# A change to a kernel

A Trainium2 kernel in raw Bass. Each change is traced through the code before it is run; then its result is given, and at the end why.

## The inputs

The reference program's inputs, by name, type and shape:

~~~text
L0_attn_x: float32 [4, 512, 128]
L0_attn_norm1_w: float32 [128]
L0_attn_norm2_w: float32 [128]
L0_attn_in_proj_w: float32 [640, 128]
L0_attn_out_proj_w: float32 [128, 128]
L0_attn_fc_w: float32 [512, 128]
L0_attn_proj_w: float32 [128, 512]
L0_ffn_w_up: float32 [512, 128]
L0_ffn_w_down: float32 [128, 512]
L1_attn_q_heads: float32 [128, 128]
L1_attn_k_heads: float32 [128, 128]
L1_attn_v_heads: float32 [128, 128]
L1_attn_output_proj: float32 [128, 128]
L1_ffn_router_w: float32 [128, 8]
L1_ffn_w1: float32 [8, 128, 512]
L1_ffn_b1: float32 [8, 512]
L1_ffn_w2: float32 [8, 512, 128]
L1_ffn_b2: float32 [8, 128]
L1_ffn_sw1: float32 [128, 512]
L1_ffn_sb1: float32 [512]
L1_ffn_sw2: float32 [512, 128]
L1_ffn_sb2: float32 [128]
L2_attn_W_qkv: float32 [128, 384]
L2_attn_b_qkv: float32 [384]
L2_attn_W_proj: float32 [128, 128]
L2_attn_b_proj: float32 [128]
L2_ffn_Win: float32 [128, 64]
L2_ffn_bin_: float32 [64]
L2_ffn_W1: float32 [64, 16]
L2_ffn_b1: float32 [64, 16]
L2_ffn_W2: float32 [64, 16]
L2_ffn_b2: float32 [64]
L2_ffn_Wout: float32 [64, 128]
L2_ffn_bout: float32 [128]
L3_attn_w_qkv: float32 [128, 384]
L3_attn_w_out: float32 [128, 128]
L3_attn_b_out: float32 [128]
L3_attn_void_q: float32 [1, 16, 1, 8]
L3_attn_void_k: float32 [1, 16, 1, 8]
L3_attn_void_v: float32 [1, 16, 1, 8]
L3_attn_attention_trace: float32 [16, 1, 1]
L3_attn_temperature_factor: float32 [16, 1, 1]
L3_ffn_ln_gamma: float32 [128]
L3_ffn_ln_beta: float32 [128]
L3_ffn_router_w: float32 [8, 128]
L3_ffn_gate_up_w: float32 [8, 512, 128]
L3_ffn_down_w: float32 [8, 128, 256]
~~~

## The kernel

This version passes the check below. Parts that the changes do not touch are left out, as marked.

~~~python
from contextlib import ExitStack
import numpy as np
import concourse.bass as bass
from concourse import mybir
F32 = mybir.dt.float32
BF16 = mybir.dt.bfloat16
U32 = mybir.dt.uint32
ALU = mybir.AluOpType
ACT = mybir.ActivationFunctionType
AX = mybir.AxisListType
P = 128
D = 128
B, S = 4, 512
NT = B * S // P
CT = S // P
H, HD = 16, 8
G, R = 4, 4
# ... lines 18 to 26 left out
EPS32 = float(np.finfo(np.float32).eps)
NEG = -1.0e30
NCOMBO = 72
NLIN = 9
UNITS = B * G
NB = 4
NJ = 8
WHOLE = B
LEAD = 12
JOBS = 2 * CT * UNITS
def words(text):
    return text.split()
def numbered(name, n):
    return " ".join(f"{name}{i}" for i in range(n))
NORM_V = "{0}.bn {0}.mv {0}.ln"
NORM_G = "{0}.va {0}.rs"
PREP_V = "{0}.lo {0}.mid {0}.low {0}.v"
EXPERTS_A = " ".join(f"x{r}.xT x{r}.xT4 " + " ".join(f"x{r}.h{i}" for i in range(8)) for r in range(2))
# ... lines 45 to 58 stand in the diff
    "m.va m.rs m.va2 m.rs2 m.lva m.lrs t.va t.rt t.rs t.s2 t.s1 t.va2 t.rt2 t.rs2 t.lva t.lrs o1.lva o1.lrs",
    "x0.id x1.id cb.lva cb.lrs o2.xb o2.lva o2.lrs ch.xb ch.lva ch.lrs o3.xb o3.lva o3.lrs r3.lva r3.lrs e.lva e.lrs"]))
TENSOR_STEPS = words(" ".join([
    "m.tr m.k m.a m.g m.v m.q m.hm m.out m.tr2", numbered("m.f", 4), "m.pr t.tr", numbered("t.u", 4), "t.dn t.sum",
    "p1.tr p1.q p1.k p1.v o1.tr o1.out r1.tr r1.lg", numbered("sh.f", 4), "sh.out", EXPERTS_T, "p2.tr p2.q p2.k p2.v",
    "o2.tr o2.out ch.tr", numbered("ch.f", NJ), "ch.out p3.tr p3.q p3.k p3.v p3.vs o3.tr o3.out r3.tr r3.lg",
    " ".join(f"e{e}.sel e{e}.p0 e{e}.p2 e{e}.p1 e{e}.p3 e{e}.dn" for e in range(E))]))
PICK = "{0}max {0}eq {0}rank {0}best {0}pick"
# ... lines 67 to 89 stand in the diff
OUT1_GPSIMD, OUT1_GPSIMD_TURNS = words("rs"), "1032"
SHARED_TENSOR, SHARED_TENSOR_TURNS = words("f01 f2 f3 out"), "1201100102232333"
SHARED_SCALAR, SHARED_SCALAR_TURNS = words("h0 h1 h2 h3"), "1122001100223333"
SHARED_VECTOR, SHARED_VECTOR_TURNS = words("y"), "1023"
COMBINE_TENSOR, COMBINE_TENSOR_TURNS = words("tr qk v"), "003112031232"
COMBINE_SCALAR, COMBINE_SCALAR_TURNS = words("xT q k"), "000131123232"
# ... lines 96 to 105 left out
class Steps:
    def __init__(self, sem, engine, chunk_steps, whole_steps):
        self.sems = [sem(f"{engine}_chunk{c}") for c in range(B)] + [sem(f"{engine}_whole")]
# ... lines 109 to 111 left out
    def did(self, c, name):
        assert self.order[c][self.count[c]] == name, (c, name, self.order[c][self.count[c]])
        self.count[c] += 1
        return self.sems[c], 1
    def at(self, c, name):
        return self.sems[c], self.number[c][name]
# ... lines 118 to 120 left out
    at = [0] * B
# ... lines 122 to 126 left out
def build_program(nc, args, out):
    ctx = ExitStack()
    with ctx:
        def sb(name, shape, dt=F32):
            return ctx.enter_context(nc.sbuf_tensor(name, shape, dt))
        def sem(name):
            return ctx.enter_context(nc.semaphore(name))
        V = Steps(sem, "vector", VECTOR_STEPS, VECTOR_WHOLE)
        A = Steps(sem, "scalar", SCALAR_STEPS, SCALAR_WHOLE)
        PO = Steps(sem, "gpsimd", GPSIMD_STEPS, GPSIMD_WHOLE)
        T = Steps(sem, "tensor", TENSOR_STEPS, TENSOR_WHOLE)
        vec, act, pool, pe, sp = nc.vector, nc.scalar, nc.gpsimd, nc.tensor, nc.sync
        LANE = 8192
        arena = sb("arena", [P, B * LANE])
        X = sb("X", [P, NT, ROW])
        VPAD = sb("VPAD", [P, UNITS * CT * R * 32])
        W0 = sb("W0", [P, 3584])
        PS = ctx.enter_context(nc.psum_tensor("PS", [P, 8, 512], F32))
        def view(base, at, shape, dt=F32, parts=P):
            n = int(np.prod(shape)) * (2 if dt == BF16 else 4) // 4
            v = base[0:parts, at:at + n]
            if dt == BF16:
                v = v.bitcast(BF16)
            names = " ".join("abcd"[:len(shape)])
            return v.rearrange(f"p ({names}) -> p {names}", **{"abcd"[i]: shape[i] for i in range(len(shape))})
        def flat(t):
            return t.rearrange("p a b -> p (a b)")
# ... lines 154 to 182 left out
                self.ss, self.va, self.rs, self.ssp = (sb(f"{n}{c}", [P, CT]) for n in ("ss", "va", "rs", "ssp"))
                self.bn6, self.mv = sb(f"bn6_{c}", [P, CT, 6]), sb(f"mv{c}", [P, CT, 2])
                self.A, self.B = 2 * c, 2 * c + 1
        lanes = [Lane(c) for c in range(B)]
# ... lines 187 to 198 left out
        GU3 = view(VPAD, 0, [E, 512])
        DN3 = view(VPAD, 4096, [E, 2, D])
        w_in, w_out0, w_fc = view(W0, 0, [5 * D]), view(W0, 640, [D]), view(W0, 768, [512])
        w_pr, w_up, w_dn = view(W0, 1280, [4, D]), view(W0, 1792, [512]), view(W0, 2304, [4, D])
        win, wout, wout1 = view(W0, 0, [NJ * P]), view(W0, 1024, [NJ, D]), view(W0, 2048, [D], parts=64)
# ... lines 204 to 216 stand in the diff
        rank, slopes, qscale2 = sb("rank", [P, E]), sb("slopes", [P, H]), sb("qscale2", [P, 1])
        ones, onesb = sb("ones", [P, P]), sb("onesb", [P, P], BF16)
        half, mhalf, two, eps32 = (sb(n, [P, CT if n in ("half", "mhalf") else 1]) for n in ("half", "mhalf", "two", "eps32"))
# ... lines 220 to 226 stand in the diff
        LG, M1, M2, G2 = (sb(n, [P, NT, E]) for n in ("LG", "M1", "M2", "G2"))
        mk, mk2, slot, kept = (sb(n, [P, NT]) for n in ("mk", "mk2", "slot", "kept"))
        M1b, slot_row = sb("M1b", [P, NT, E], BF16), sb("slot_row", [P, E])
        scatter_to, token_rows = sb("scatter_to", [P, 2, NT], U32), sb("token_rows", [P, 2, NT])
        share = sb("share", [P, 2, NT])
# ... lines 232 to 247 left out
        fixed_rows = nc.dram_tensor("fixed_rows", (2, P - NCOMBO, 2, R, S), BF16, kind="Internal").ap()
        rows16 = nc.dram_tensor("rows16", (2, NLIN + 2, S), BF16, kind="Internal").ap()
# ... lines 250 to 256 stand in the diff
            sem(n) for n in ("zeroed", "cast16", "rows_in", "shared_in", "bias_in"))
        spilled = [sem(f"spilled{c}") for c in range(B)]
        max_in = [sem(f"max_in{s}") for s in range(NB)]
        score_in = [sem(f"score_in{s}") for s in range(NB)]
        image_rows, blank_rows = sem("image_rows"), sem("blank_rows")
        max_row = [sem(f"max_row{s}") for s in range(NB)]
        ring_filled, ring_free, scored, exped = (sem(n) for n in ("ring_filled", "ring_free", "scored", "exped"))
        valued, evacuated, max_high, max_low, inverted = (
            sem(n) for n in ("valued", "evacuated", "max_high", "max_low", "inverted"))
        void_low, void_max, void_sum, void_exp, void_part, void_added = (
            sem(n) for n in ("void_low", "void_max", "void_sum", "void_exp", "void_part", "void_added"))
        token_in = sem("token_in")
        scattered, gathered = [sem(f"scattered{n}") for n in range(3)], [sem(f"gathered{c}") for c in range(B)]
        expert_x, returned, expert_w = [sem(f"expert_x{k}") for k in range(B)], [sem(f"returned{k}") for k in range(B)], sem("expert_w")
        out_done = sem("out_done")
# ... lines 272 to 313 left out
        def sync_program():
            def load(s, dst, src):
                sp.dma_start(dst, src).then_inc(s, 16)
            def attention_loads(a, u):
                s, which = u % NB, 1 if ATT[a]["lin"] else 0
                c, heads = u // G, slice(u % G * R, u % G * R + R)
# ... lines 320 to 340 left out
            def constant_rows(a, c):
                if a == 0:
                    sp.wait_ge(*T.at(c, "t.sum"))
                else:
                    sp.wait_ge(scored, scores_of_unit(a - 1, UNITS - 1))
                    sp.wait_ge(*(T.at(c, "x1.o4") if a == 1 else T.at(c, "ch.out")))
# ... lines 347 to 360 left out
            def spills_and_first_loads(a, tag):
# ... lines 362 to 364 left out
                spills(1, tag, a)
                constant_rows(a, 1)
# ... lines 367 to 388 stand in the diff
                load(l1_in, wqkv1[:, i], args["L1_attn_" + n])
            load(l1_in, wo1[:], args["L1_attn_output_proj"])
            load(moe_in, rw1[:], args["L1_ffn_router_w"])
            load(moe_in, sb1[:], args["L1_ffn_sb1"])
            load(moe_in, sb2[:], args["L1_ffn_sb2"].unsqueeze(0).broadcast_to([P, D]))
# ... lines 394 to 418 left out
            sp.wait_ge(*PO.at(WHOLE, "zeros"))
# ... lines 420 to 455 left out
            for c in range(B):
                sp.wait_ge(*V.at(c, "e.ln"))
                sp.dma_start(out_tiles[:, c * CT:(c + 1) * CT, :], lanes[c].X).then_inc(out_done, 16)
            sp.wait_ge(out_done, 16 * B)
        def tensor_program():
# ... lines 461 to 466 left out
            def token_major(c, b, lhs, rhs, nf, name):
                for j in range(CT):
# ... lines 469 to 479 stand in the diff
            def projections(c, tag, wq, wk):
                L = lanes[c]
# ... lines 482 to 491 left out
            def out_projection(c, tag, w):
                L = lanes[c]
# ... lines 494 to 500 stand in the diff
                        pe.wait_ge(*V.at(c, "m.xn"))
# ... lines 502 to 514 stand in the diff
                        pe.wait_ge(*A.at(c, "m.a"))
                        product(c, L.A, w_in[:, 2 * D:3 * D], L.xT, "m.v")
                    elif step == "q":
# ... lines 518 to 523 stand in the diff
                        pe.wait_ge(*V.at(c, "m.y"))
                        token_major(c, L.A, lambda f, j: L.tmp["k"][:, j * P:(j + 1) * P], lambda f: w_out0, 1, "m.out")
                    elif step == "tr2":
# ... lines 527 to 532 stand in the diff
                    elif step in ("f2", "f3"):
                        n = int(step[1])
                        pe.wait_ge(*A.at(c, f"m.h{n - 2}"))
                        product(c, (L.A, L.B)[n % 2], w_fc[:, n * P:(n + 1) * P], L.xT, f"m.f{n}")
                    elif step == "pr":
                        pe.wait_ge(*A.at(c, "m.h3"))
                        token_major(c, L.A, lambda f, j: L.hT[:, f, j * P:(j + 1) * P], lambda f: w_pr[:, f, :], 4, "m.pr")
                    elif step == "t.tr":
                        pe.wait_ge(*V.at(c, "t.xn"))
# ... lines 542 to 548 stand in the diff
                    elif step in ("u2", "u3"):
                        n = int(step[1])
                        pe.wait_ge(*A.at(c, f"t.h{n - 2}"))
                        product(c, (L.A, L.B)[n % 2], w_up[:, n * P:(n + 1) * P], L.xT, f"t.u{n}")
                    elif step == "dn":
                        pe.wait_ge(*A.at(c, "t.h3"))
                        token_major(c, L.A, lambda f, j: L.hT[:, f, j * P:(j + 1) * P], lambda f: w_dn[:, f, :], 4, "t.dn")
                    elif step == "sum":
# ... lines 557 to 559 left out
                        mm.then_inc(*T.did(c, "t.sum"))
                    elif step == "p.tr":
                        turned_input(c, "p1", "t.ln")
                    elif step == "p.qk":
                        if c == 0:
                            pe.wait_ge(l1_in, 64)
# ... lines 566 to 568 left out
            def attention(a):
# ... lines 570 to 577 left out
                if a == 0:
                    pe.wait_ge(*PO.at(WHOLE, "vp1"))
# ... lines 580 to 622 left out
                def values(block):
# ... lines 624 to 802 left out
            def gates3():
                pe.wait_ge(*V.at(WHOLE, "w2"))
                for h in range(2):
# ... lines 806 to 809 left out
                    mm.then_inc(*T.did(WHOLE, f"w3.{h}"))
            def experts3():
                pe.wait_ge(ffn3_in, 32)
                pe.wait_ge(*A.at(WHOLE, "w3.1"))
                pe.wait_ge(*V.at(WHOLE, "sel"))
                for beat, c in wave(6 * E, 1):
                    L, e, part = lanes[c], beat // 6, beat % 6
                    if part == 0:
                        if e > 0:
                            pe.wait_ge(*V.at(c, f"e{e - 1}.h1"))
                        pe.matmul(bank(L.A), sel16[:, e, :], turned_w3[:, c * S:(c + 1) * S], start=True, stop=True
                                  ).then_inc(*T.did(c, f"e{e}.sel"))
                    elif part < 5:
# ... lines 823 to 825 left out
                        elif part == 3:
                            pe.wait_ge(*V.at(c, f"e{e}.h0"))
# ... lines 828 to 830 left out
                    else:
                        pe.wait_ge(*V.at(c, f"e{e}.h1"))
                        for f in range(2):
                            for j in range(CT):
# ... lines 835 to 841 stand in the diff
            routing1()
            shared_expert()
# ... lines 844 to 852 left out
        def scalar_program():
# ... lines 854 to 859 left out
            def operand(c, tag, n, scale, bias):
                L, part = lanes[c], "qk"[n]
                b = (L.B, L.A)[n]
                act.wait_ge(*T.at(c, f"{tag}.{part}"))
# ... lines 864 to 869 stand in the diff
                    M = L.tmp
                    if step == "sq":
                        act.wait_ge(x_in[c], 16)
                        act.activation(L.sq, L.X, ACT.Square).then_inc(*A.did(c, "m.sq"))
# ... lines 874 to 885 left out
                    elif step == "hm":
                        activated(c, "m.hm", L.A, M["q"], ACT.Ln, "m.lnq", bias=eps32[:, 0:1])
                        act.wait_ge(*A.at(c, "m.lnq"))
                        act.activation(M["q"], M["q"], ACT.Exp, scale=-0.5).then_inc(*A.did(c, "m.rq"))
                    elif step == "sq2":
                        act.wait_ge(*V.at(c, "m.x1"))
                        act.activation(L.sq, L.x1, ACT.Square).then_inc(*A.did(c, "m.sq2"))
                    elif step == "xT2":
                        evacuate(c, "m.tr2", L.B, L.xT, "m.xT2")
# ... lines 895 to 903 stand in the diff
                        n = int(step[3])
                        activated(c, f"t.u{n}", (L.A, L.B)[n % 2], L.hT[:, n, :], ACT.Gelu, f"t.h{n}")
                        if n == 3:
                            act.wait_ge(*A.at(c, "t.h3"))
                            act.activation(L.hsq, L.hT, ACT.Square).then_inc(*A.did(c, "t.hh"))
# ... lines 909 to 1052 left out
        def vector_program():
# ... lines 1054 to 1057 left out
            def statistics(c, src, tag):
# ... lines 1059 to 1065 left out
                t.then_inc(*V.did(c, tag + ".mv"))
            def normalised(c, src, dst, tag):
                L = lanes[c]
                vec.wait_ge(*PO.at(c, tag + ".lrs"))
                for j in range(CT):
                    t = vec.tensor_scalar(dst[:, j, :], src[:, j, :], L.mv[:, j, 0:1], L.rs[:, j:j + 1], ALU.subtract, ALU.mult)
                t.then_inc(*V.did(c, tag + ".ln"))
            def splits(c, tag):
                L = lanes[c]
                vec.wait_ge(*A.at(c, tag + ".k"))
                vec.tensor_tensor(L.pair, L.pair, L.parts[:, :, 0, :], ALU.subtract).then_inc(*V.did(c, tag + ".lo"))
# ... lines 1077 to 1079 left out
                vec.tensor_tensor(L.parts[:, :, 2, :], L.pair, L.parts[:, :, 1, :], ALU.subtract).then_inc(*V.did(c, tag + ".low"))
            def head_values(c, tag, bias=None):
                L = lanes[c]
                vec.wait_ge(*T.at(c, tag + ".v"))
                for j in range(CT):
# ... lines 1085 to 1087 left out
                        t = vec.tensor_copy(o, i)
                    else:
# ... lines 1090 to 1119 stand in the diff
                for step, c in taken(LAYER0_VECTOR, LAYER0_VECTOR_TURNS):
                    L = lanes[c]
                    M = L.tmp
                    first = M["heads"].rearrange("p (c s) -> p c s", s=SCAN)[:, :, 0:1]
                    if step == "ss":
                        vec.wait_ge(*A.at(c, "m.sq"))
                        vec.tensor_reduce(L.ss[:], L.sq, AX.X, ALU.add).then_inc(*V.did(c, "m.ss"))
# ... lines 1127 to 1133 stand in the diff
                        vec.tensor_copy(M["cut"], M["clamped"]).then_inc(*V.did(c, "m.cut"))
                        vec.tensor_copy(first, M["clamped"].rearrange("p (c s) -> p c s", s=SCAN)[:, :, 0:1]).then_inc(*V.did(c, "m.heads"))
                        vec.wait_ge(*V.at(c, "m.heads"))
                        vec.memset(M["cut"].rearrange("p (c s) -> p c s", s=SCAN)[:, :, 0:1], 0.0).then_inc(*V.did(c, "m.cut0"))
                        vec.wait_ge(*V.at(c, "m.cut0"))
                        vec.tensor_tensor_scan(M["a"], M["cut"], M["heads"], 0.0, ALU.mult, ALU.add).then_inc(*V.did(c, "m.pre"))
# ... lines 1140 to 1147 left out
                        vec.tensor_tensor_scan(M["cut"], M["clamped"], M["u"], 0.0, ALU.mult, ALU.add).then_inc(*V.did(c, "m.mem"))
                    elif step == "y":
                        vec.wait_ge(*A.at(c, "m.rq"))
# ... lines 1151 to 1154 left out
                        vec.tensor_tensor(M["k"], M["k"], M["v"], ALU.subtract).then_inc(*V.did(c, "m.y1"))
# ... lines 1156 to 1159 left out
                    elif step == "x1":
                        vec.wait_ge(*T.at(c, "m.out"))
                        vec.scalar_tensor_tensor(L.x1, chunk_of(L.A), RES, L.X, ALU.mult, ALU.add).then_inc(*V.did(c, "m.x1"))
                    elif step == "ss2":
                        vec.wait_ge(*A.at(c, "m.sq2"))
                        vec.tensor_reduce(L.ss[:], L.sq, AX.X, ALU.add).then_inc(*V.did(c, "m.ss2"))
                    elif step == "xn2":
                        vec.wait_ge(*PO.at(c, "m.rs2"))
                        vec.tensor_tensor(L.xn, L.x1, spread(L.rs), ALU.mult).then_inc(*V.did(c, "m.xn2"))
                    elif step == "tot":
                        vec.wait_ge(*T.at(c, "m.pr"))
                        vec.scalar_tensor_tensor(L.tot, chunk_of(L.A), RES, L.x1, ALU.mult, ALU.add).then_inc(*V.did(c, "m.t"))
                        vec.wait_ge(*V.at(c, "m.t"))
                        vec.tensor_tensor(L.tot, L.tot, L.X, ALU.add).then_inc(*V.did(c, "m.tot"))
                        vec.wait_ge(*V.at(c, "m.tot"))
# ... lines 1175 to 1183 stand in the diff
                        vec.wait_ge(*V.at(c, "t.rcp"))
                        vec.tensor_tensor(L.xn, L.X, spread(L.rs), ALU.mult).then_inc(*V.did(c, "t.xn"))
                    elif step == "ssp":
                        vec.wait_ge(*T.at(c, "t.sum"))
                        vec.tensor_copy(L.ssp[:], PS[:, L.B, 0:CT]).then_inc(*V.did(c, "t.ssp"))
                    elif step == "t.tot":
                        vec.wait_ge(*PO.at(c, "t.rs2"))
                        vec.reciprocal(L.rs[:], L.va[:]).then_inc(*V.did(c, "t.rcp2"))
                        vec.wait_ge(*V.at(c, "t.rcp2"))
# ... lines 1193 to 1202 left out
                    else:
                        vec.wait_ge(*PO.at(WHOLE, "vp1"))
# ... lines 1205 to 1302 left out
            def slots_of(c, M, counted):
# ... lines 1304 to 1306 left out
                vec.tensor_scalar(G2[:], pos, float(CAP), None, ALU.is_lt).then_inc(*V.did(WHOLE, tag + ".fits"))
# ... lines 1308 to 1314 left out
                vec.tensor_reduce(slot[:], G2[:], AX.X, ALU.add).then_inc(*V.did(WHOLE, tag + ".slot"))
                vec.wait_ge(*V.at(WHOLE, tag + ".slot"))
                vec.tensor_reduce(kept[:], M[:], AX.X, ALU.add).then_inc(*V.did(WHOLE, tag + ".any"))
# ... lines 1318 to 1321 left out
                vec.wait_ge(*V.at(WHOLE, tag + ".dst"))
                vec.tensor_copy(scatter_to[:, c], slot[:]).then_inc(*V.did(WHOLE, tag + ".to"))
# ... lines 1324 to 1329 stand in the diff
                vec.tensor_copy(M1b[:], M1[:]).then_inc(*V.did(WHOLE, "mask1"))
                slots_of(0, M1, "pos1")
                vec.tensor_copy(M1b[:], M2[:]).then_inc(*V.did(WHOLE, "mask2"))
                vec.wait_ge(*T.at(WHOLE, "pos2"))
                vec.tensor_copy(M1b[:], M1[:]).then_inc(*V.did(WHOLE, "mask1k"))
                slots_of(1, M2, "pos2all")
                for n, M in ((0, M1), (1, M2)):
                    vec.tensor_tensor(M[:], M[:], LG[:], ALU.mult).then_inc(*V.did(WHOLE, f"sh{n}m"))
                    vec.wait_ge(*V.at(WHOLE, f"sh{n}m"))
                    vec.tensor_reduce(share[:, n], M[:], AX.X, ALU.add).then_inc(*V.did(WHOLE, f"sh{n}"))
# ... lines 1340 to 1342 left out
                vec.tensor_scalar(mk[:], mk[:], EPS32, None, ALU.max).then_inc(*V.did(WHOLE, "she"))
# ... lines 1344 to 1347 left out
            def later_weights():
# ... lines 1349 to 1351 left out
                vec.tensor_tensor(binr[:], binr[:], cw1[:], ALU.mult).then_inc(*V.did(WHOLE, "l2.bw"))
                vec.wait_ge(*V.at(WHOLE, "l2.bw"))
                vec.tensor_tensor(cb1[:], cb1[:], binr[:], ALU.add).then_inc(*V.did(WHOLE, "l2.b"))
                vec.tensor_tensor(wout, wout, cw2[:].unsqueeze(2).broadcast_to([P, NJ, D]), ALU.mult).then_inc(*V.did(WHOLE, "l2.w"))
                vec.tensor_copy(cb2w[:], cb2[:].broadcast_to([64, P])).then_inc(*V.did(WHOLE, "l2.c"))
# ... lines 1357 to 1485 left out
            def experts3():
                for beat, c in wave(6 * E, 1):
# ... lines 1488 to 1491 left out
                    elif part in (2, 4):
# ... lines 1493 to 1497 left out
                        vec.tensor_tensor(L.h2[:, f, :], bank(L.A), L.gate[:, f, :], ALU.mult).then_inc(*V.did(c, f"e{e}.h{f}"))
                for c in range(B):
                    L = lanes[c]
                    vec.wait_ge(*T.at(c, f"e{E - 1}.dn"))
# ... lines 1502 to 1521 left out
        def gpsimd_program():
            def inverse_root(c, src, scale, eps, va, rs):
                L = lanes[c]
                pool.tensor_scalar(L.va[:], src, scale, eps, ALU.mult, ALU.add).then_inc(*PO.did(c, va))
                pool.wait_ge(*PO.at(c, va))
                pool.tensor_tensor(L.rs[:], L.va[:], mhalf[:, 0:CT], ALU.pow).then_inc(*PO.did(c, rs))
# ... lines 1528 to 1561 stand in the diff
            def layer0():
                for step, c in taken(LAYER0_GPSIMD, LAYER0_GPSIMD_TURNS):
                    L = lanes[c]
                    if step == "rs":
# ... lines 1566 to 1580 stand in the diff
                        pool.wait_ge(*PO.at(c, "t.s2"))
# ... lines 1582 to 1588 stand in the diff
                for step, c in taken(OUT1_GPSIMD, OUT1_GPSIMD_TURNS):
                    norm(c, "o1")
            def scatter():
                pool.wait_ge(zeroed, 32)
                pool.wait_ge(*PO.at(WHOLE, "ids"))
# ... lines 1594 to 1598 left out
                for h, half_tiles in enumerate((slice(0, NT // 2), slice(NT // 2, NT))):
                    pool.wait_ge(scattered[h], 16 * NT // 2)
                    pool.tensor_copy(X[:, half_tiles, D], token_rows[:, 1, half_tiles]).then_inc(*PO.did(WHOLE, "ids1" + "ab"[h]))
# ... lines 1602 to 1695 left out
def layout(x):
# ... lines 1697 to 1756 left out
    rk, rq = np.zeros((NLIN + 2, S), f), np.zeros((NLIN + 2, S), f)
# ... lines 1758 to 1777 left out
    arrays, args = {}, {}
    for name, a in layout(inputs).items():
        arrays["in_" + name] = a
        args[name] = nc.dram_tensor("in_" + name, a.shape, mybir.dt.from_np(a.dtype), kind="ExternalInput").ap()
# ... lines 1782 to 1785 left out
~~~

## The check

Each version is built for the chip and then run in the instruction-level simulator with its race detector on. The run must end, and the outputs must be finite and agree with the reference within bounds. A version can fail by a data race, a semaphore race, a deadlock, NaN or inf, wrong values, a read of memory that it has not written, or a refusal by the build. The simulator fills memory that was never written with NaN and refuses most reads of bytes that still belong to an earlier tile.

## Change 1, to the kernel above

~~~diff
--- before.py
+++ after.py
@@ -45,14 +45,14 @@
 EXPERTS_T = " ".join(f"x{r}.tr " + numbered(f"x{r}.f", 8) + f" x{r}.o x{r}.o4" for r in range(2))
 VECTOR_STEPS = words(" ".join([
     "m.ss m.xn m.cl m.cut m.heads m.cut0 m.pre m.inv m.u m.uu m.mem m.qn m.y0 m.y1 m.y2 m.y m.x1 m.ss2 m.xn2",
-    "m.t m.tot", NORM_V.format("m"), "t.ss t.rcp t.xn t.ssp t.rcp2 t.tot", NORM_V.format("t"), PREP_V.format("p1"),
+    "m.t m.tot", NORM_V.format("m"), "t.rcp t.xn t.ssp t.rcp2 t.tot", NORM_V.format("t"), PREP_V.format("p1"),
     "o1.tot", NORM_V.format("o1"), "r1.lg sh.t sh.y x0.y x0.y4 x1.y x1.y4",
     "cb.a cb.tot", NORM_V.format("cb"), PREP_V.format("p2"),
     "o2.tot", NORM_V.format("o2"), "ch.tot", NORM_V.format("ch"), PREP_V.format("p3"), "p3.vs",
     "o3.tot", NORM_V.format("o3"), NORM_V.format("r3"), "r3.lg",
     " ".join(f"e{e}.x e{e}.h0 e{e}.h1" for e in range(E)), "e.tot", NORM_V.format("e")]))
 SCALAR_STEPS = words(" ".join([
-    "m.sq m.xT m.k m.a m.g m.v m.qq m.lnq m.rq m.sq2 m.xT2", numbered("m.h", 4), "t.sq t.xT", numbered("t.h", 4), "t.hh",
+    "m.sq m.xT m.k m.a m.g m.v m.qq m.lnq m.rq m.sq2 m.xT2", numbered("m.h", 4), "t.xT", numbered("t.h", 4), "t.hh",
     "p1.xT p1.q p1.k o1.xT r1.xT", numbered("sh.h", 4), EXPERTS_A, "p2.xT p2.q p2.k",
     "o2.xT ch.xT", numbered("ch.h", NJ), "p3.xT p3.q p3.k o3.xT r3.xT", " ".join(f"e{e}.g0 e{e}.g1" for e in range(E))]))
 GPSIMD_STEPS = words(" ".join([
@@ -67,23 +67,22 @@
 SOFT = "{0}max {0}sub {0}sum {0}rcp {0}prob"
 SLOT = "{0}fits {0}kept {0}at {0}own {0}slot {0}any {0}off {0}dst {0}to"
 VECTOR_WHOLE = words(" ".join([
-    "bf",
-    " ".join(f"{w}.sum {w}.th {w}.nth {w}.gt {w}.lt {w}.sgn {w}.d {w}.w" for w in ("up", "dn")), "win wfc",
+    "win up.sum dn.sum th nth wfc",
     SOFT.format("s1."), PICK.format("a1."), "not1 rest1", PICK.format("b1."), "row mask1", SLOT.format("c0."), "mask2 mask1k",
     SLOT.format("c1."), "sh0m sh0 sh1m sh1 shs she shr share",
     "bq l2.bw l2.b l2.w l2.c q3.n q3.a q3.m q3.p q3.r q3.q vk.s vv.c vv.o vq0 vq1 l2.bo",
     "s3.max s3.sub s3.sum s3.eps s3.rcp s3.prob s3.clip", PICK.format("a3."), "not3 rest3", PICK.format("b3."), "both3 gate3 w0 w0r w1 w2 sel"]))
 SCALAR_WHOLE = words("s1.exp vk.t vk.w s3.exp w3.0 w3.1")
-GPSIMD_WHOLE = words("ids heads ones onesb half mhalf two eps zeros vp0 vp1 ids1a ids1b")
-TENSOR_WHOLE = words("up dn pos1 pos2 pos2all vk.t vk.w l2.b w3.0 w3.1")
+GPSIMD_WHOLE = words("two eps mhalf half heads ones onesb zeros bf " + " ".join(f"{w}.gt {w}.lt {w}.sgn {w}.d {w}.w" for w in ("up", "dn")) + " ids vp0 vp1 ids1a ids1b")
+TENSOR_WHOLE = words("sums pos1 pos2 pos2all vk.t vk.w l2.b w3.0 w3.1")
 LAYER0_TENSOR = words("tr k a g v q hm out tr2 f01 f2 f3 pr t.tr u01 u2 u3 dn sum p.tr p.qk p.v")
-LAYER0_SCALAR = words("sq xT k a g v q hm sq2 xT2 h0 h1 h2 h3 t.sq t.xT t.h0 t.h1 t.h2 t.h3 p.xT p.q p.k")
-LAYER0_VECTOR = words("ss xn decay memory y x1 ss2 xn2 tot ln t.ss t.xn ssp t.tot t.ln split values")
-LAYER0_GPSIMD = words("rs rs2 lrs t.rs hh t.rs2 t.lrs")
+LAYER0_SCALAR = words("sq xT k a g v q hm sq2 xT2 h0 h1 h2 h3 t.xT t.h0 t.h1 t.h2 t.h3 p.xT p.q p.k")
+LAYER0_VECTOR = words("ss xn decay memory y x1 ss2 xn2 tot ln t.xn ssp t.tot t.ln split values")
+LAYER0_GPSIMD = words("rs rs2 lrs hh t.rs2 t.lrs")
 LAYER0_TENSOR_TURNS = "0100110200101122312202323130302300301131121222302013001301013212130202012121333332322333"
-LAYER0_SCALAR_TURNS = "01230100101200101122102232323013300300231111132022223100013300112311232202002131133333222333"
-LAYER0_VECTOR_TURNS = "01230123010010201021213123230230303101112220200113100332311223322333"
-LAYER0_GPSIMD_TURNS = "0123012030112020101132322333"
+LAYER0_SCALAR_TURNS = "0123010010120010112210223232301330030231111320222310001330011231122202002131133333222333"
+LAYER0_VECTOR_TURNS = "0123012301001020102121312323023033101122020011310032311223322333"
+LAYER0_GPSIMD_TURNS = "012301203120010113222333"
 OUT1_TENSOR, OUT1_TENSOR_TURNS = words("tr out r.tr lg"), "1010232311003232"
 OUT1_SCALAR, OUT1_SCALAR_TURNS = words("xT r.xT"), "10231032"
 OUT1_VECTOR, OUT1_VECTOR_TURNS = words("tot ln lg"), "101301230232"
@@ -204,13 +203,13 @@
         w2qkv, w2p = view(W0, 2816, [3 * D]), view(W0, 3200, [D])
         w3qkv, w3o = view(W0, 2176, [3 * D]), view(W0, 2560, [D])
         turned_w3 = view(W0, 0, [B * S], BF16, 3 * E)
-        wt, wt2 = view(arena, lanes[3].big, [512]), view(arena, lanes[3].big + 512, [512])
+        over_w, under_w = view(VPAD, 0, [2, 512]), view(VPAD, 1024, [2, 512])
         oT = view(arena, lanes[3].big + 512, [S])
         s1w, s2w = view(arena, lanes[0].tail, [512]), view(arena, lanes[1].tail, [4, D])
         eb2 = [view(arena, lanes[2 + e // 4].tail + D * (e % 4), [D]) for e in range(E)]
         selr = view(W0, 1024, [E, P], parts=3 * E)
         masks = ("causal_kq", "causal_qk", "alibi_kq", "alibi_qk", "tri")
-        cst = {n: view(arena, lanes[3].big + 1024 + P * i, [P]) for i, n in enumerate(masks)}
+        cst = {n: view(VPAD, 2048 + P * i, [P]) for i, n in enumerate(masks)}
         cst["ident"], cst["headmean"] = sb("c_ident", [P, P])[:], sb("c_headmean", [P, P])[:]
         bf = {n: sb("b_" + n, [P, P], BF16) for n in ("ident",) + masks}
         ident = cst["ident"]
@@ -220,7 +219,7 @@
         zeros = sb("zeros", [P, ROW])
         n1, n2 = sb("n1", [P, 1]), sb("n2", [P, 1])
         wqkv1, wo1 = sb("wqkv1", [P, 3, D]), sb("wo1", [P, D])
-        wsum, thr = sb("wsum", [P, 1]), sb("thr", [P, 2])
+        wsum, thr = sb("wsum", [P, 2]), sb("thr", [P, 4])
         negm, nmp = sb("negm", [P, 2, R, CT]), sb("nmp", [P, 2, R, CT], BF16)
         mT, rden = sb("mT", [32, NB, P], BF16), sb("rden", [P, R * CT])
         rw1, sb1, sb2, eb1 = sb("rw1", [P, E]), sb("sb1", [P, 4]), sb("sb2", [P, D]), sb("eb1", [P, E, 4])
@@ -250,7 +249,8 @@
         max_rows16 = nc.dram_tensor("max_rows16", (3, 8, S), BF16, kind="Internal").ap()
         out_tiles = out.rearrange("b (j p) d -> p (b j) d", p=P)
         x_in = [sem(f"x_in{c}") for c in range(B)]
-        const_in, l0_in, tern_in, l1_in, moe_in = (sem(n) for n in ("const_in", "l0_in", "tern_in", "l1_in", "moe_in"))
+        const_in, ident_in, mask_in, win_in, fc_in = (sem(n) for n in ("const_in", "ident_in", "mask_in", "win_in", "fc_in"))
+        l0_in, tern_in, l1_in, moe_in = (sem(n) for n in ("l0_in", "tern_in", "l1_in", "moe_in"))
         l2_in, l2w_in, l3_in, l3w_in, ffn3_in, select_in = (
             sem(n) for n in ("l2_in", "l2w_in", "l3_in", "l3w_in", "ffn3_in", "select_in"))
         zeroed, cast16, rows_in, shared_in, bias_in = (
@@ -367,22 +367,18 @@
                 attention_loads(a, 1)
                 spills(2, tag, a)
                 spills(3, tag, a)
-            load(x_in[0], lanes[0].X, args["x"][0].rearrange("(j p) d -> p j d", p=P))
-            load(l0_in, w_in, args["L0_attn_in_proj_w"])
-            load(l0_in, n1[:], args["L0_attn_norm1_w"])
-            load(l0_in, n2[:], args["L0_attn_norm2_w"])
-            load(l0_in, w_fc, args["L0_attn_fc_w"])
-            load(const_in, ident, args["c_ident"])
-            load(const_in, cst["headmean"], args["c_headmean"])
-            for c in range(1, B):
+            for c in range(B):
                 load(x_in[c], lanes[c].X, args["x"][c].rearrange("(j p) d -> p j d", p=P))
-            load(token_in, token_rows[:], args["c_token_rows"])
             load(tern_in, w_up, args["L0_ffn_w_up"])
             load(tern_in, w_dn, args["L0_ffn_w_down"].rearrange("(f p) d -> p f d", p=P))
+            load(l0_in, cst["headmean"], args["c_headmean"])
+            load(fc_in, n2[:], args["L0_attn_norm2_w"])
+            load(fc_in, w_fc, args["L0_attn_fc_w"])
             load(l0_in, w_out0, args["L0_attn_out_proj_w"])
             load(l0_in, w_pr, args["L0_attn_proj_w"].rearrange("(f p) d -> p f d", p=P))
-            for n in ("causal_kq", "causal_qk", "alibi_kq", "alibi_qk", "tri"):
-                load(const_in, cst[n], args["c_" + n])
+            for n in masks:
+                load(mask_in, cst[n], args["c_" + n])
+            load(token_in, token_rows[:], args["c_token_rows"])
             for t, n in ((rank, "c_rank"), (slopes, "c_slopes"), (qscale2, "c_qscale2")):
                 load(const_in, t[:], args[n])
             for i, n in enumerate(("q_heads", "k_heads", "v_heads")):
@@ -469,11 +465,10 @@
                     for f in range(nf):
                         mm = pe.matmul(PS[:, b, j * D:(j + 1) * D], lhs(f, j), rhs(f), start=(f == 0), stop=(f == nf - 1))
                 mm.then_inc(*T.did(c, name))
-            def ternary_weights():
+            def weight_sums():
                 pe.wait_ge(*PO.at(WHOLE, "ones"))
-                for n, w in enumerate(("up", "dn")):
-                    pe.wait_ge(*V.at(WHOLE, w + ".sum"))
-                    pe.matmul(PS[:, 6 + n, 0:1], ones[:], wsum[:], start=True, stop=True).then_inc(*T.did(WHOLE, w))
+                pe.wait_ge(*V.at(WHOLE, "dn.sum"))
+                pe.matmul(PS[:, 7, 0:2], ones[:], wsum[:], start=True, stop=True).then_inc(*T.did(WHOLE, "sums"))
             def turned_input(c, tag, done):
                 pe.wait_ge(*V.at(c, done))
                 turn(c, lanes[c].A, lanes[c].X, tag + ".tr")
@@ -494,7 +489,7 @@
                 pe.wait_ge(*A.at(c, tag + ".xT"))
                 token_major(c, L.B, lambda f, j: L.xT[:, j * P:(j + 1) * P], lambda f: w, 1, tag + ".out")
             def layer0():
-                pe.wait_ge(const_in, 160)
+                pe.wait_ge(ident_in, 16)
                 for step, c in taken(LAYER0_TENSOR, LAYER0_TENSOR_TURNS):
                     L = lanes[c]
                     if step == "tr":
@@ -502,13 +497,16 @@
                         turn(c, L.A, L.xn, "m.tr")
                     elif step == "k":
                         if c == 0:
-                            pe.wait_ge(l0_in, 96)
-                            pe.wait_ge(*V.at(WHOLE, "wfc"))
+                            pe.wait_ge(*V.at(WHOLE, "win"))
+                        if c == 3:
+                            pe.wait_ge(*V.at(WHOLE, "th"))
                         pe.wait_ge(*A.at(c, "m.xT"))
                         product(c, L.B, w_in[:, D:2 * D], L.xT, "m.k")
                     elif step == "a":
                         product(c, L.A, w_in[:, 3 * D:4 * D], L.xT, "m.a")
                     elif step == "g":
+                        if c == 0:
+                            weight_sums()
                         pe.wait_ge(*A.at(c, "m.k"))
                         product(c, L.B, w_in[:, 4 * D:5 * D], L.xT, "m.g")
                     elif step == "v":
@@ -518,6 +516,8 @@
                         pe.wait_ge(*A.at(c, "m.g"))
                         product(c, L.B, w_in[:, 0:D], L.xT, "m.q")
                     elif step == "hm":
+                        if c == 0:
+                            pe.wait_ge(l0_in, 48)
                         pe.wait_ge(*A.at(c, "m.qq"))
                         product(c, L.A, cst["headmean"], L.tmp["q"], "m.hm")
                     elif step == "out":
@@ -527,6 +527,8 @@
                         pe.wait_ge(*V.at(c, "m.xn2"))
                         turn(c, L.B, L.xn, "m.tr2")
                     elif step == "f01":
+                        if c == 0:
+                            pe.wait_ge(*V.at(WHOLE, "wfc"))
                         pe.wait_ge(*A.at(c, "m.xT2"))
                         for n in range(2):
                             product(c, (L.A, L.B)[n], w_fc[:, n * P:(n + 1) * P], L.xT, f"m.f{n}")
@@ -542,7 +544,7 @@
                         turn(c, L.B, L.xn, "t.tr")
                     elif step == "u01":
                         if c == 0:
-                            pe.wait_ge(*V.at(WHOLE, "dn.w"))
+                            pe.wait_ge(*PO.at(WHOLE, "dn.w"))
                         pe.wait_ge(*A.at(c, "t.xT"))
                         for n in range(2):
                             product(c, (L.A, L.B)[n], w_up[:, n * P:(n + 1) * P], L.xT, f"t.u{n}")
@@ -835,7 +837,6 @@
                                 mm = pe.matmul(PS[:, L.B, j * D:(j + 1) * D], L.h2[:, f, j * P:(j + 1) * P], DN3[:, e, f, :],
                                                start=(e == 0 and f == 0 and j == 0), stop=True, skip_group_check=True)
                         mm.then_inc(*T.did(c, f"e{e}.dn"))
-            ternary_weights()
             layer0()
             attention(0)
             out_and_route1()
@@ -864,6 +865,9 @@
                 act.activation(L.parts[:, n, 0, :], bank(b), ACT.Identity, scale=scale, bias=bias)
                 act.activation(L.pair[:, n, :], bank(b), ACT.Identity, scale=scale, bias=bias).then_inc(*A.did(c, f"{tag}.{part}"))
             def layer0():
+                act.dma_start(w_in, args["L0_attn_in_proj_w"]).then_inc(win_in, 16)
+                act.dma_start(n1[:], args["L0_attn_norm1_w"]).then_inc(win_in, 16)
+                act.dma_start(ident, args["c_ident"]).then_inc(ident_in, 16)
                 act.wait_ge(*PO.at(WHOLE, "eps"))
                 for step, c in taken(LAYER0_SCALAR, LAYER0_SCALAR_TURNS):
                     L = lanes[c]
@@ -895,9 +899,6 @@
                     elif step in ("h0", "h1", "h2", "h3"):
                         n = int(step[1])
                         activated(c, f"m.f{n}", (L.A, L.B)[n % 2], L.hT[:, n, :], ACT.Silu, f"m.h{n}")
-                    elif step == "t.sq":
-                        act.wait_ge(*V.at(c, "m.ln"))
-                        act.activation(L.sq, L.X, ACT.Square).then_inc(*A.did(c, "t.sq"))
                     elif step == "t.xT":
                         evacuate(c, "t.tr", L.B, L.xT, "t.xT")
                     elif step in ("t.h0", "t.h1", "t.h2", "t.h3"):
@@ -1090,30 +1091,18 @@
                         t = vec.tensor_tensor(o, i, bias.rearrange("p (g r d) -> p g r d", g=G, r=R), ALU.add)
                 t.then_inc(*V.did(c, tag + ".v"))
             def start():
-                vec.wait_ge(const_in, 160)
-                for n in bf:
-                    t = vec.tensor_copy(bf[n][:], cst[n])
-                t.then_inc(*V.did(WHOLE, "bf"))
+                vec.wait_ge(win_in, 32)
+                vec.tensor_scalar(w_in, w_in, n1[:, 0:1], None, ALU.mult).then_inc(*V.did(WHOLE, "win"))
+            def weight_sums():
                 vec.wait_ge(tern_in, 32)
                 for n, (tag, w) in enumerate((("up", w_up), ("dn", flat(w_dn)))):
-                    if n:
-                        vec.wait_ge(*T.at(WHOLE, "up"))
-                    vec.tensor_reduce(wsum[:], w, AX.X, ALU.add, apply_absolute_value=True).then_inc(*V.did(WHOLE, tag + ".sum"))
-                    vec.wait_ge(*T.at(WHOLE, tag))
-                    vec.tensor_scalar(thr[:, 0:1], PS[:, 6 + n, 0:1], 0.5 / (D * 512), None, ALU.mult).then_inc(*V.did(WHOLE, tag + ".th"))
-                    vec.wait_ge(*V.at(WHOLE, tag + ".th"))
-                    vec.tensor_scalar(thr[:, 1:2], thr[:, 0:1], -1.0, None, ALU.mult).then_inc(*V.did(WHOLE, tag + ".nth"))
-                    vec.wait_ge(*V.at(WHOLE, tag + ".nth"))
-                    vec.tensor_scalar(wt, w, thr[:, 0:1], None, ALU.is_gt).then_inc(*V.did(WHOLE, tag + ".gt"))
-                    vec.tensor_scalar(wt2, w, thr[:, 1:2], None, ALU.is_lt).then_inc(*V.did(WHOLE, tag + ".lt"))
-                    vec.wait_ge(*V.at(WHOLE, tag + ".lt"))
-                    vec.tensor_tensor(wt, wt, wt2, ALU.subtract).then_inc(*V.did(WHOLE, tag + ".sgn"))
-                    vec.wait_ge(*V.at(WHOLE, tag + ".sgn"))
-                    vec.tensor_tensor(wt, wt, w, ALU.subtract).then_inc(*V.did(WHOLE, tag + ".d"))
-                    vec.wait_ge(*V.at(WHOLE, tag + ".d"))
-                    vec.tensor_tensor(w, w, wt, ALU.add).then_inc(*V.did(WHOLE, tag + ".w"))
-                vec.wait_ge(l0_in, 96)
-                vec.tensor_scalar(w_in, w_in, n1[:, 0:1], None, ALU.mult).then_inc(*V.did(WHOLE, "win"))
+                    vec.tensor_reduce(wsum[:, n:n + 1], w, AX.X, ALU.add, apply_absolute_value=True).then_inc(*V.did(WHOLE, tag + ".sum"))
+            def thresholds():
+                vec.wait_ge(*T.at(WHOLE, "sums"))
+                vec.tensor_scalar(thr[:, 0:2], PS[:, 7, 0:2], 0.5 / (D * 512), None, ALU.mult).then_inc(*V.did(WHOLE, "th"))
+                vec.wait_ge(*V.at(WHOLE, "th"))
+                vec.tensor_scalar(thr[:, 2:4], thr[:, 0:2], -1.0, None, ALU.mult).then_inc(*V.did(WHOLE, "nth"))
+                vec.wait_ge(fc_in, 32)
                 vec.tensor_scalar(w_fc, w_fc, n2[:, 0:1], None, ALU.mult).then_inc(*V.did(WHOLE, "wfc"))
             def layer0():
                 vec.wait_ge(*PO.at(WHOLE, "heads"))
@@ -1127,7 +1116,11 @@
                     elif step == "xn":
                         vec.wait_ge(*PO.at(c, "m.rs"))
                         vec.tensor_tensor(L.xn, L.X, spread(L.rs), ALU.mult).then_inc(*V.did(c, "m.xn"))
+                        if c == 3:
+                            weight_sums()
                     elif step == "decay":
+                        if c == 0:
+                            thresholds()
                         vec.wait_ge(*A.at(c, "m.a"))
                         vec.tensor_scalar(M["clamped"], M["a"], 0.6, 0.9995, ALU.max, ALU.min).then_inc(*V.did(c, "m.cl"))
                         vec.wait_ge(*V.at(c, "m.cl"))
@@ -1175,9 +1168,6 @@
                         statistics(c, L.tot, "m")
                     elif step == "ln":
                         normalised(c, L.tot, L.X, "m")
-                    elif step == "t.ss":
-                        vec.wait_ge(*A.at(c, "t.sq"))
-                        vec.tensor_reduce(L.ss[:], L.sq, AX.X, ALU.add).then_inc(*V.did(c, "t.ss"))
                     elif step == "t.xn":
                         vec.wait_ge(*PO.at(c, "t.rs"))
                         vec.reciprocal(L.rs[:], L.va[:]).then_inc(*V.did(c, "t.rcp"))
@@ -1324,6 +1314,7 @@
             def routing1():
                 for c in range(B):
                     vec.wait_ge(*V.at(c, "r1.lg"))
+                vec.wait_ge(const_in, 16 * 3)
                 softmax("s1", 0.0)
                 top2(1)
                 vec.tensor_scalar(slot_row[:], rank[:], -float(CAP), float(CAP * E), ALU.mult, ALU.add).then_inc(*V.did(WHOLE, "row"))
@@ -1528,34 +1519,60 @@
             def norm(c, tag):
                 pool.wait_ge(*V.at(c, tag + ".mv"))
                 inverse_root(c, lanes[c].mv[:, :, 1], 1.0, 1e-5, tag + ".lva", tag + ".lrs")
-            def root(c, src, n, tag):
-                L, k = lanes[c], "" if n == D else "2"
-                pool.tensor_scalar(L.va[:], src, 1.0 / n, 0.0, ALU.mult, ALU.add).then_inc(*PO.did(c, f"t.va{k}"))
-                pool.wait_ge(*PO.at(c, f"t.va{k}"))
-                pool.tensor_tensor(L.rs[:], L.va[:], half[:, 0:CT], ALU.pow).then_inc(*PO.did(c, f"t.rt{k}"))
-                pool.wait_ge(*PO.at(c, f"t.rt{k}"))
-                pool.tensor_scalar(L.va[:], L.rs[:], 1.0, 1e-8, ALU.mult, ALU.add).then_inc(*PO.did(c, f"t.rs{k}"))
+            def root_of_normalised(c):
+                L = lanes[c]
+                pool.tensor_tensor(L.va[:], L.mv[:, :, 1], half[:, 0:CT], ALU.pow).then_inc(*PO.did(c, "t.va"))
+                pool.wait_ge(*PO.at(c, "t.va"))
+                pool.tensor_tensor(L.va[:], L.va[:], L.rs[:], ALU.mult).then_inc(*PO.did(c, "t.rt"))
+                pool.wait_ge(*PO.at(c, "t.rt"))
+                pool.tensor_scalar(L.va[:], L.va[:], 1.0, 1e-8, ALU.mult, ALU.add).then_inc(*PO.did(c, "t.rs"))
+            def root_of_sum(c):
+                L = lanes[c]
+                pool.tensor_scalar(L.va[:], L.ssp[:], 1.0 / 512, 0.0, ALU.mult, ALU.add).then_inc(*PO.did(c, "t.va2"))
+                pool.wait_ge(*PO.at(c, "t.va2"))
+                pool.tensor_tensor(L.rs[:], L.va[:], half[:, 0:CT], ALU.pow).then_inc(*PO.did(c, "t.rt2"))
+                pool.wait_ge(*PO.at(c, "t.rt2"))
+                pool.tensor_scalar(L.va[:], L.rs[:], 1.0, 1e-8, ALU.mult, ALU.add).then_inc(*PO.did(c, "t.rs2"))
             def biased(c, tag, bias):
                 L = lanes[c]
                 pool.tensor_tensor(L.x1, L.X, bias[:].unsqueeze(1).broadcast_to([P, CT, D]), ALU.add).then_inc(*PO.did(c, tag + ".xb"))
             def start():
-                pool.wait_ge(token_in, 16)
-                pool.tensor_copy(X[:, :, D], token_rows[:, 0]).then_inc(*PO.did(WHOLE, "ids"))
+                pool.memset(two[:], 2.0).then_inc(*PO.did(WHOLE, "two"))
+                pool.memset(eps32[:], EPS32).then_inc(*PO.did(WHOLE, "eps"))
+                pool.memset(mhalf[:], -0.5).then_inc(*PO.did(WHOLE, "mhalf"))
+                pool.memset(half[:], 0.5).then_inc(*PO.did(WHOLE, "half"))
                 for L in lanes:
                     t = pool.memset(L.tmp["heads"], 0.0)
                 t.then_inc(*PO.did(WHOLE, "heads"))
                 pool.memset(ones[:], 1.0).then_inc(*PO.did(WHOLE, "ones"))
                 pool.memset(onesb[:], 1.0).then_inc(*PO.did(WHOLE, "onesb"))
-                pool.memset(half[:], 0.5).then_inc(*PO.did(WHOLE, "half"))
-                pool.memset(mhalf[:], -0.5).then_inc(*PO.did(WHOLE, "mhalf"))
-                pool.memset(two[:], 2.0).then_inc(*PO.did(WHOLE, "two"))
-                pool.memset(eps32[:], EPS32).then_inc(*PO.did(WHOLE, "eps"))
                 pool.memset(zeros[:], 0.0).then_inc(*PO.did(WHOLE, "zeros"))
                 pool.dma_start(rows16[0], args["c_rows_q"]).then_inc(cast16, 16)
                 pool.dma_start(rows16[1], args["c_rows_k"]).then_inc(cast16, 16)
                 pool.dma_start(max_rows16, args["c_max_rows"]).then_inc(cast16, 16)
-                pool.wait_ge(*PO.at(WHOLE, "mhalf"))
+                pool.wait_ge(*PO.at(WHOLE, "half"))
+            def half_masks():
+                pool.wait_ge(mask_in, 16 * len(masks))
+                pool.wait_ge(ident_in, 16)
+                for n in bf:
+                    t = pool.tensor_copy(bf[n][:], cst[n])
+                t.then_inc(*PO.did(WHOLE, "bf"))
+            def ternary_weights():
+                pool.wait_ge(*V.at(WHOLE, "nth"))
+                for n, (tag, w) in enumerate((("up", w_up), ("dn", flat(w_dn)))):
+                    above, below = over_w[:, n], under_w[:, n]
+                    pool.tensor_scalar(above, w, thr[:, n:n + 1], None, ALU.is_gt).then_inc(*PO.did(WHOLE, tag + ".gt"))
+                    pool.tensor_scalar(below, w, thr[:, 2 + n:3 + n], None, ALU.is_lt).then_inc(*PO.did(WHOLE, tag + ".lt"))
+                    pool.wait_ge(*PO.at(WHOLE, tag + ".lt"))
+                    pool.tensor_tensor(above, above, below, ALU.subtract).then_inc(*PO.did(WHOLE, tag + ".sgn"))
+                    pool.wait_ge(*PO.at(WHOLE, tag + ".sgn"))
+                    pool.tensor_tensor(above, above, w, ALU.subtract).then_inc(*PO.did(WHOLE, tag + ".d"))
+                    pool.wait_ge(*PO.at(WHOLE, tag + ".d"))
+                    pool.tensor_tensor(w, w, above, ALU.add).then_inc(*PO.did(WHOLE, tag + ".w"))
             def value_columns():
+                pool.wait_ge(token_in, 16)
+                pool.tensor_copy(X[:, :, D], token_rows[:, 0]).then_inc(*PO.did(WHOLE, "ids"))
+                pool.wait_ge(*PO.at(WHOLE, "dn.w"))
                 pool.memset(VPAD[:], 0.0).then_inc(*PO.did(WHOLE, "vp0"))
                 pool.wait_ge(*PO.at(WHOLE, "vp0"))
                 pool.memset(VP.rearrange("p u j r d -> p (u j r) d")[:, :, HD:HD + 1], 1.0).then_inc(*PO.did(WHOLE, "vp1"))
@@ -1566,15 +1583,16 @@
                         pool.wait_ge(*V.at(c, "m.ss"))
                         inverse_root(c, L.ss[:], 1.0 / D, 1e-6, "m.va", "m.rs")
                         if c == B - 1:
+                            half_masks()
+                            ternary_weights()
                             value_columns()
                     elif step == "rs2":
                         pool.wait_ge(*V.at(c, "m.ss2"))
                         inverse_root(c, L.ss[:], 1.0 / D, 1e-6, "m.va2", "m.rs2")
                     elif step == "lrs":
                         norm(c, "m")
-                    elif step == "t.rs":
-                        pool.wait_ge(*V.at(c, "t.ss"))
-                        root(c, L.ss[:], D, "t")
+                        pool.wait_ge(*PO.at(c, "m.lrs"))
+                        root_of_normalised(c)
                     elif step == "hh":
                         pool.wait_ge(*A.at(c, "t.hh"))
                         pool.tensor_tensor(L.hsq[:, 0:2], L.hsq[:, 0:2], L.hsq[:, 2:4], ALU.add).then_inc(*PO.did(c, "t.s2"))
@@ -1582,7 +1600,7 @@
                         pool.tensor_tensor(L.hsq[:, 0], L.hsq[:, 0], L.hsq[:, 1], ALU.add).then_inc(*PO.did(c, "t.s1"))
                     elif step == "t.rs2":
                         pool.wait_ge(*V.at(c, "t.ssp"))
-                        root(c, L.ssp[:], 512, "t")
+                        root_of_sum(c)
                     else:
                         norm(c, "t")
             def out_and_route1():
~~~

### Trace

1. The diff, hunk by hunk.
 - Step lists: `t.ss`, `t.sq` leave; `bf` and the ternary names move to `GPSIMD_WHOLE`; `TENSOR_WHOLE` gets `sums`; three turn strings shorten.
 - Views: `over_w`, `under_w` and five masks move from `lanes[3].big` to `VPAD`; `wsum` becomes [P,2], `thr` [P,4].
 - Semaphores: `ident_in`, `mask_in`, `win_in`, `fc_in` are new. Loads are reordered; three go to the ScalarE queue.
 - TensorE: one `weight_sums` into bank 7 inside g of chunk 0; waits move to first users.
 - ScalarE: `t.sq` is removed. VectorE: `start` shrinks; `weight_sums`, `thresholds` are placed in the loop; `routing1` waits `const_in`.
 - GpSimd: memsets reordered, `half_masks`, `ternary_weights`, two root functions.

2. Do the new orders agree with the lists? `did` asserts each name. GpSimd start does two, eps, mhalf, half, heads, ones, onesb, zeros; then rs of chunk 3 does bf, up.*, dn.*, ids, vp0, vp1. That is the list. VectorE does win, then up.sum and dn.sum after xn of chunk 3 (turn 7), then th, nth, wfc at decay of chunk 0 (turn 8). That matches too. GpSimd chunk steps stay `m.lva m.lrs t.va t.rt t.rs t.s2 t.s1`, which `lrs` then `hh` produce.

3. Turn lengths: VectorE has 16 steps by 4 = 64 characters, ScalarE 22 by 4 = 88, GpSimd 6 by 4 = 24; counting each string gives those totals, and each digit stands six times in GpSimd's.

4. Load counts. `l0_in`: headmean, `w_out0`, `w_pr` = 48, awaited at hm of chunk 0. `fc_in`: `n2`, `w_fc` = 32. `tern_in`: 32. `win_in`: `w_in`, `n1` = 32. `mask_in`: five = 80. `const_in`: rank, slopes, qscale2 = 48 = 16 * 3. Each wait is for the full total, so no partial 16s can satisfy it; the Trainium skill's DMA page states that only the full count means the data landed.

5. Do chunk-0 guards precede the other chunks? In TensorE's string chunk 0 has k at index 2, g 6, hm 11, f01 29, u01 49. Chunk 1 has k at 4, hm at 17, f01 at 37 and is only at t.tr at 50. The guards come first on that in-order queue.

6. Bank 7 is lane 3's `L.B`. `pe.matmul(PS[:, 7, 0:2], ...)` is at index 6; VectorE reads it into `thr`. The next writer of bank 7 is k of chunk 3, index 22, and `if c == 3: pe.wait_ge(*V.at(WHOLE, "th"))` stands before it. tr of chunk 3 (index 16) uses bank 6. So a collision is ruled out by that wait. The operand `wsum` has both columns, since dn.sum's count includes up.sum; `ones` is awaited.

7. Is there a cycle? TensorE g0 waits for dn.sum, which needs xn of chunks 0 to 3, hence GpSimd's four rs; those come before its stop on nth. VectorE then waits for sums, and `ones` came in GpSimd's start. nth frees GpSimd before any rs2. Later: VectorE ln of chunk 3 (turn 50) needs GpSimd lrs 3 (turn 17), behind t.lrs of chunk 1 (16), which needs VectorE t.tot 1 (45). tot 3 at 46 feeds lrs 3. GpSimd hh1 at 13 needs t.xn 1 at VectorE 37, which needs lrs 1 at 9. t.rs2 0 at 12 needs ssp at 40; t.xn 2 at 41 needs lrs 2 at 10. No loop closes back.

8. `VPAD` is 16*4*4*32 = 8192 words. `over_w` is 0 to 1024, `under_w` 1024 to 2048, masks 2048 to 2688: disjoint. `half_masks` waits 80 and `ident_in` before reading. `value_columns` waits dn.w before `pool.memset(VPAD[:], 0.0)`; that count lies above bf, so mask reads are finished. TensorE attention waits vp1, which is above bf, before taking the bf16 masks. VectorE values wait vp1 as well.

9. Ternary arithmetic: `over_w[:, n]` and w are both [P,512]. gt and lt precede the wait on lt, whose count includes gt; sgn, d and w each wait for the previous. All operands are SBUF, so GpSimd's lack of PSUM is not met. `thr[:, 2 + n:3 + n]` is the negative of `thr[:, n:n + 1]`: [up, dn, -up, -dn]. TensorE reads `w_up` only after `PO.at(WHOLE, "dn.w")`.

10. Is the new root the same value? `L.X` is (tot - mean)*rs, with no gain. Its mean square is var*rs^2, so its root is sqrt(var)*rs. The code forms `L.va = mv1**0.5`, times `L.rs`, plus 1e-8. Only rounding differs. `half` is ready: start waits for it.

11. Removing t.sq and t.ss removes the chain that ordered m.ln before t.xn. Can t.xn read `L.X` early? t.rs depends on m.lrs, not on m.ln. In VectorE's order ln of chunk 1 is turn 36 and t.xn turn 37, adjacent. But `vec.wait_ge(*V.at(c, "t.rcp"))` counts on the same chunk semaphore, one above m.ln, so it cannot pass before ln's increment. The read is ordered.

12. `L.rs`: reciprocal overwrites it after ln read it on the same queue, with no wait for `m.ln` between. That is a write after a read. The Trainium skill warns of read after write between adjacent VectorE instructions; it also calls the queue strict FIFO and says the next instruction starts once the pipe empties unless not held. ln's reads precede its end, and four per-tile instructions are issued first, so the write follows them. GpSimd's read of `L.rs` in t.rt is below t.rs, which VectorE waits on. `L.va` is rewritten only after m.lrs is awaited. `mv` is rewritten by the t statistics after t.rs was awaited.

13. Moved constants: ScalarE waits eps, with two before it. ident is loaded by ScalarE's queue and TensorE waits `ident_in` 16. rank is read in routing1 after its wait. Readers of qscale2 are in left-out lines; nothing printed shows an early one.

14. Weighing: no certain fault was found. The riskiest new access is t.xn reading `L.X` without the old chain, closed by the wait on t.rcp; next is bank 7, closed by the th wait at k of chunk 3. Residual doubt lies in unseen readers of the moved constants and in the rs overwrite. The forecast is a pass.

Verdict before the run: it passes the check (chance of passing: 76 in 100).

### Result

The version deadlocked.

~~~text
DeadlockException: Deadlock detected!
simulate(): machine quiescent with 76 timeline(s) still parked — deadlock:
  core 0 I-10582: parked on SemWait { wait: SyncWait { sync_type: semaphore, id: 115, ant_name: Some("tensor_chunk0"), wait_mode: sem_ge_imm, wait_value: Some(14), wait_reg: None }, receive_overhead_ns: 7 }
  core 0 I-116: parked on SemWait { wait: SyncWait { sync_type: semaphore, id: 100, ant_name: Some("vector_chunk0"), wait_mode: sem_ge_imm, wait_value: Some(34), wait_reg: None }, receive_overhead_ns: 0 }
  core 0 I-13362: parked on SemWait { wait: SyncWait { sync_type: semaphore, id: 100, ant_name: Some("vector_chunk0"), wait_mode: sem_ge_imm, wait_value: Some(23), wait_reg: None }, receive_overhead_ns: 35 }
[cut]
~~~

## Trying a fix

The message shows VectorE at `tot` of chunk 0: `tensor_chunk0` 14 is `m.pr`. Counts 23 and 34 of `vector_chunk0` are `m.mv` and `p1.mid`, behind that stop. TensorE runs pr of chunk 0 at turn 35, waiting for `m.h3`, and tr2 of chunk 1 at turn 36. The new `LAYER0_SCALAR_TURNS` has lost the 0 after `h2` of chunk 0. So ScalarE takes xT2 of chunk 1 first, which needs that `m.tr2`, and puts `h3` of chunk 0 later: a cycle. All four chunks lost their fourteenth turn, `h3`, instead of the fifteenth, `t.sq`; the counts still agree. A repair must remove the `t.sq` turns from the old string. The vector and GpSimd strings drop theirs correctly, so only this string needs mending.

~~~diff
--- before.py
+++ after.py
@@ -81,5 +81,5 @@
 LAYER0_GPSIMD = words("rs rs2 lrs hh t.rs2 t.lrs")
 LAYER0_TENSOR_TURNS = "0100110200101122312202323130302300301131121222302013001301013212130202012121333332322333"
-LAYER0_SCALAR_TURNS = "0123010010120010112210223232301330030231111320222310001330011231122202002131133333222333"
+LAYER0_SCALAR_TURNS = "0123010010120010112210223232301330030023111113222223000133001131123220200211133333222333"
 LAYER0_VECTOR_TURNS = "0123012301001020102121312323023033101122020011310032311223322333"
 LAYER0_GPSIMD_TURNS = "012301203120010113222333"
~~~

ScalarE now issues `h3` of chunk 0 before xT2 of chunk 1, so TensorE can finish pr and go on to tr2. The string keeps 88 turns, 22 per chunk, and the remaining steps keep the order of the passing kernel. No wait or count changes. What remains is a fault hidden behind the deadlock, chiefly a race over `L.rs` or a left-out reader of the moved constants; a pass is likely. Chance of passing: 84 in 100.

The patched version failed with a data race.

~~~text
RaceCondition: Single-core race (core 0)
WRITE(rs1) without proper synchronization with prior op READ(rs1) which is DVE instruction #109, but this WRITE is only synchronized with DVE instructions through #107.
Prior Instruction I-10627 : DVE TensorScalarPtr wait:S[gpsimd_chunk1]>=6 out=[dt.float32@X_set+516:[[2064, 128], [1, 128]]] in=[dt.float32@arena_set+9728:[[32768, 128], [1, 128]], dt.float32@mv1_set:[[8, 128], [1, 1]], dt.float32@rs1_set:[[4, 128], [1, 1]]] op0=AluOpType.subtract reverse0=False op1=AluOpType.mult reverse1=False apply_transpose=False is_tensor_scalar_addr=False is_scalar_tensor_tensor=False is_tensor_tensor_scan=False negate_second_output=False 
Current Instruction I-10632 : DVE Reciprocal wait:S[gpsimd_chunk1]>=9 out=[dt.float32@rs1_set:[[4, 128], [1, 4]]] in=[dt.float32@va1_set:[[4, 128], [1, 4]]]  update:S[vector_chunk1]++1
~~~

### A second try, on top of the first

The first fault is gone: the run now gets past the deadlock to a race that it hid. The READ of `rs1` is I-10627, DVE instruction 109, the last tile of `normalised` for chunk 1; it carries the `m.ln` increment. I-10632 is the reciprocal of `t.xn`, which writes `rs1`, and is ordered only through instruction 107. Its wait, `gpsimd_chunk1` 9, is `t.rs`. The change removed `t.sq`, which waited for `m.ln`, and `t.ss`; `root_of_normalised` now follows `m.lrs` alone, so `t.rs` no longer implies `m.ln`. Step 12 trusted queue order; the wait on `t.rcp` comes after the write. A repair has to await `m.ln` before the reciprocal. The write of `t.rcp2` needs none: `t.rs2` follows `t.ssp`, which counts above `t.xn`.

~~~diff
--- before.py
+++ after.py
@@ -1170,4 +1170,5 @@
                         normalised(c, L.tot, L.X, "m")
                     elif step == "t.xn":
+                        vec.wait_ge(*V.at(c, "m.ln"))
                         vec.wait_ge(*PO.at(c, "t.rs"))
                         vec.reciprocal(L.rs[:], L.va[:]).then_inc(*V.did(c, "t.rcp"))
~~~

VectorE will see `m.ln` of the same chunk complete before `t.rcp` overwrites `L.rs`. That increment comes from an earlier instruction of the same queue, so the wait can add no cycle, and no count changes. `L.va` and `mv` are already covered by `m.lrs`, `t.rs` and `t.ssp`. What remains is another dependence that only the removed `t.sq` chain or an unprinted reader carried, so a pass is likely. Chance of passing: 84 in 100.

The patched version passed the check.

The patched version passes, and each edit was run in turn; it was not run on a chip. The patch cures both faults, keeps all that the change set out to do, and lets no `t.rcp` overlap its chunk's `m.ln`. One reading is false: "the last tile of `normalised` for chunk 1; it carries the `m.ln` increment". I-10627 reads `rs1` from column 0 and shows no update, so it is the first tile.

## Why change 1 failed

Waits block an in-order stream, so the order in each turn string is part of the synchronisation. Before the change, each chunk's fourteenth digit kept `h3` ahead of the steps that TensorE could feed only after `pr`. The Trainium skill's PSUM page calls ScalarE's queue strict FIFO and has MATMULs start in program order, so a chip would hang too. The message as cut prints neither TensorE's nor ScalarE's stop, and the body of `evacuate` is left out: the cycle is read from the turn strings and the printed arguments, and the first try, which changed that one string alone, ended it.

The second rule is the race detector's. It accepts a write over an earlier VectorE instruction's operand, by an instruction that does not itself read that operand, only where the reader's completion is ordered before it, and it did not take queue order for that. The run does not show whether a chip would let the reciprocal's write reach `L.rs` before a tile's read; the added wait orders the two either way. Formerly the chain `m.ln`, `t.sq`, `t.ss`, `t.rs` supplied the order.

The trace in hindsight. Step 7 asked "Is there a cycle?" and answered "No loop closes back" after following VectorE, GpSimd and TensorE's early waits. ScalarE's string was never walked. Step 3 counted lengths and, for GpSimd's string, how often each digit stands; neither says which step's turn was dropped. Comparing the old and new strings would have shown it: formerly chunk 0's `h3` preceded chunk 1's `xT2`; afterwards it follows.

Step 7's finding is therefore false, and step 14 rested on it. Step 5's order of TensorE guards is correct, but covers only the weights and constants that TensorE reads.

Step 12 raised the overwrite of `L.rs` after `ln` read it and closed it by queue order. The run after the first try refused exactly that, and the patched version awaits `m.ln` before the reciprocal. Step 11's ordering of the `L.X` read holds, but its wait stands after the write of `L.rs` and cannot order it.

To carry over. When a step is removed from a list interleaved by a turn string, check that the digit dropped is that step's own ordinal for each chunk, then walk every engine's string against the others for a wait whose producer stands behind the waiter. Check also which accesses the removed step's waits had ordered, reads as well as overwrites.
